# A change to a kernel

A Trainium2 kernel in Tile for eight cores. Each change is traced through the code before it is run; then its result is given, and at the end why.

## The inputs

From the reference program:

~~~python
kernel_name = 'mk_conv_seq_d2_conv_nhwc64_3f072b'
~~~

The reference program's inputs, by name, type and shape, before any split over the cores:

~~~text
x: bfloat16 [2, 256, 64, 64]
L0_conv_w_theta: bfloat16 [128, 256]
L0_conv_b_theta: bfloat16 [128]
L0_conv_w_phi: bfloat16 [128, 256]
L0_conv_b_phi: bfloat16 [128]
L0_conv_w_g: bfloat16 [128, 256]
L0_conv_b_g: bfloat16 [128]
L0_conv_w_out: bfloat16 [256, 128]
L0_conv_b_out: bfloat16 [256]
L1_conv_norm1_g: bfloat16 [256]
L1_conv_norm1_b: bfloat16 [256]
L1_conv_qkv_w: bfloat16 [768, 256]
L1_conv_qkv_b: bfloat16 [768]
L1_conv_rpb_table: bfloat16 [225, 8]
L1_conv_proj_w: bfloat16 [256, 256]
L1_conv_proj_b: bfloat16 [256]
L1_conv_gaze_w: bfloat16 [9, 9, 1, 256]
L1_conv_gaze_b: bfloat16 [256]
L1_conv_norm2_g: bfloat16 [256]
L1_conv_norm2_b: bfloat16 [256]
L1_conv_fc1_w: bfloat16 [1024, 256]
L1_conv_fc1_b: bfloat16 [1024]
L1_conv_fc2_w: bfloat16 [256, 1024]
L1_conv_fc2_b: bfloat16 [256]
~~~

## The kernel

This version passes the check below.

~~~python
import numpy as np
import ml_dtypes
import concourse.bass as bass
from concourse import mybir
from concourse.kernels.custom_comms.mesh import tile_mesh_allgather_device, tile_mesh_alltoall_device
BF = mybir.dt.bfloat16
F32 = mybir.dt.float32
ALU = mybir.AluOpType
AF = mybir.ActivationFunctionType
AX = mybir.AxisListType
GROUPS = [list(range(8))]
UNIT = 904
RATE = 430
SWITCH = 107
LAG = 200
LO, HI = 1e-30, 1e30
def input_shard_spec():
    return {"L1_conv_gaze_w": (None, None, None, ("core_a", "core_b", "hbm"))}
def _perm_tables():
    ident = np.eye(128, dtype=np.float32)
    J = np.zeros((128, 128), np.float32)
    for par in range(2):
        for x in range(64):
            nx, wx = divmod(x, 8)
            J[par * 64 + 63 - (wx * 8 + nx), par * 64 + x] = 1
    return np.stack([ident, J], axis=1).astype(ml_dtypes.bfloat16)
def kernel(tc, ins, outs):
    nc = tc.nc
    with nc.allow_non_contiguous_dma("layout loads"), nc.allow_low_precision("bf16 compute"):
        _Kernel(tc, ins, outs).run()
class _Kernel:
    def __init__(self, tc, ins, outs):
        self.tc, self.nc, self.ins, self.out = tc, tc.nc, ins, outs[0]
    def run(self):
        tc = self.tc
        from contextlib import ExitStack
        with ExitStack() as st:
            P = lambda **k: st.enter_context(tc.tile_pool(**k))
            self.c1 = P(name="c1", bufs=1)
            self.w2 = P(name="w2", bufs=2)
            self.w4 = P(name="w4", bufs=4)
            self.dr = P(name="dr", bufs=1, space=bass.MemoryType.DRAM)
            self.ps = P(name="ps", bufs=2, space=bass.MemoryType.PSUM)
            self.pa = P(name="pa", bufs=1, space=bass.MemoryType.PSUM)
            self.rr = 0
            self.only = None
            self.first = []
            self.tail = False
            self.chains = []
            self.credit = 0.0
            self.now = 0.0
            self.clk = {}
            self.banks = [0.0, 0.0]
            self.used = 0
            self.kv = [[], []]
            self.kvt = [None, None]
            self.a0 = [None, None]
            self.L = [dict(b=0), dict(b=1)]
            PE, ACT, DVE = mybir.EngineType.PE, mybir.EngineType.Activation, mybir.EngineType.DVE
            self.setup_a()
            self.theta(0)
            for _ in self.proj_chunk(0):
                pass
            with tc.manual_schedule(engines={PE, ACT, DVE}):
                self.body()
    def body(self):
        parts = [(0, 0, 4), (0, 4, 2), (0, 6, 2), (1, 0, 4), (1, 4, 2), (1, 6, 2)]
        ev = {k[:2]: dict(done=False, t=0.0) for k in parts}
        pj = self.chain(self.proj_gen())
        sc = self.chain(self.setup_c(), pj)
        po = self.chain(self.proj_own(), pj)
        th = self.chain(self.theta_gen(1), po)
        s00 = self.chain(self.stage1(0, 0, 4), ev[0, 0], sc)
        k00 = self.chain(self.keys_queries(0, 0, 4), s00)
        sd = self.chain(self.setup_d(), sc, th)
        s04 = self.chain(self.stage1(0, 4, 2), ev[0, 4], sc)
        k04 = self.chain(self.keys_queries(0, 4, 2), s04)
        s06 = self.chain(self.stage1(0, 6, 2, send=0), ev[0, 6], sc, s04)
        k06 = self.chain(self.keys_queries(0, 6, 2), s06)
        self.sent = [dict(done=False, t=0.0) for b in range(2)]
        c0 = self.chain(self.conv(0), self.sent[0])
        a0 = self.chain(self.attn(0), k00, k04, k06)
        p0 = [self.chain(self.proj(0, q), a0, c0, pri=1) for q in range(2)]
        s10 = self.chain(self.stage1(1, 0, 4), ev[1, 0], s06, pri=1)
        s14 = self.chain(self.stage1(1, 4, 2), ev[1, 4], s10, pri=0)
        k10 = self.chain(self.keys_queries(1, 0, 4), s10, a0, pri=2)
        s16 = self.chain(self.stage1(1, 6, 2, send=0), ev[1, 6], s10, pri=0)
        k14 = self.chain(self.keys_queries(1, 4, 2), s14, a0, pri=3)
        m0 = [self.chain(self.mlp_h(0, q), ev[1, 6], p0[q], pri=1) for q in range(2)]
        self.first, self.gelus = [s14, *p0, *m0], [*p0, *m0]
        k16 = self.chain(self.keys_queries(1, 6, 2), s16, pri=2)
        a1 = self.chain(self.attn(1), k10, k14, k16, *m0, pri=2)
        c1 = self.chain(self.conv(1), self.sent[1], c0, pri=1)
        for q in range(2):
            self.chain(self.mlp_o(0, q), m0[q], pri=5)
        for q in range(2):
            p = self.chain(self.proj(1, q), a1, c1, pri=0)
            h = self.chain(self.mlp_h(1, q), p, pri=1)
            self.chain(self.mlp_o(1, q), h, pri=2 * q)
        self.stream(parts, ev, {1: [pj], 3: [po, sc, th]})
        self.tail = True
        self.drain()
    def chain(self, gen, *after, pri=0):
        c = dict(gen=gen, after=after, done=False, t=0.0, ready=0.0, last=None, pri=pri, hold=False)
        self.chains.append(c)
        return c
    def able(self, c):
        return all(d["done"] for d in c["after"])
    def start_time(self, c):
        return max([c["ready"]] + [d["t"] for d in c["after"]])
    def advance(self, c, now):
        self.used = 0
        try:
            cost = c["gen"].send(c["last"])
        except StopIteration:
            c["done"] = True
            self.chains.remove(c)
            return 0
        t = now
        tb = None
        for k, v in cost.items():
            if k == "lat":
                t += v
            elif k in ("until", "hold"):
                pass
            elif k == "bg":
                self.clk["pool"] = max(self.clk.get("pool", 0), t) + v
            else:
                if k == "pe" and self.tail:
                    v *= 1.2
                t = max(self.clk.get(k, 0), t) + v
                self.clk[k] = t
                if k != "pe" and tb is None:
                    tb = t
        c["hold"] = cost.get("hold", False)
        for _ in range(self.used):
            self.banks.pop(0)
            self.banks.append(tb or t)
        c["t"] = c["last"] = t
        c["ready"] = cost.get("until", t + LAG)
        return cost.get("pe", 0)
    def step(self, rate):
        self.now += UNIT
        self.credit = min(self.credit + rate, 700.0)
        first = True
        while self.credit > 0:
            for c in self.chains:
                if (self.able(c) and self.start_time(c) <= self.now and self.banks[0] <= self.now + 200
                        and self.clk.get("dve", 0) <= self.now + 1200):
                    break
            else:
                return
            if first:
                self.credit -= SWITCH
            first = False
            self.credit -= self.advance(c, self.now)
    def drain(self, only=None):
        while self.chains:
            cs = [c for c in self.chains if self.able(c) and (only is None or c in only)]
            if not cs:
                break
            t = max(min(self.start_time(c) for c in cs), self.clk.get("pe", 0))
            c = min((c for c in cs if self.start_time(c) <= t), key=lambda c: c["pri"])
            self.keep_warm(self.start_time(c))
            self.advance(c, self.start_time(c))
    def keep_warm(self, until):
        n = int((until - self.clk.get("pe", 0) - 150) / 60)
        if not self.tail or n < 4:
            return
        p = self.ps.tile([128, 512], F32, tag="ox", name="warm")
        for _ in range(min(n, 60)):
            self.nc.tensor.matmul(p[:, 0:128], self.ident, self.ident, start=True, stop=True)
        self.clk["pe"] = until
    def bank(self, dtype=F32):
        if self.only is not None:
            return self.only
        n = 512 if dtype == F32 else 1024
        self.used += 1
        if not self.tail:
            return self.ps.tile([128, n], dtype, tag="ox", name="ox")
        self.rr += 1
        which = self.rr % 3
        if which == 0:
            return self.ps.tile([128, n], dtype, tag="ox", name="ox")
        if which == 1:
            return self.pa.tile([128, n], dtype, tag="acc%d" % (self.rr // 3 % 2), name="oxa")
        return self.ps.tile([128, n], dtype, tag="S", name="oxs")
    def transposes(self, blocks, evac):
        nc = self.nc
        t = self.bank(BF)
        for i, a in enumerate(blocks):
            nc.tensor.transpose(t[:, i * 128:(i + 1) * 128], a, self.ident)
        evac(t[:, :len(blocks) * 128])
    def setup_a(self):
        nc, ins, c1 = self.nc, self.ins, self.c1
        tab = nc.inline_tensor(_perm_tables(), name="permtab")
        pt = c1.tile([128, 2, 128], BF, name="permt")
        nc.scalar.dma_start(out=pt[:], in_=tab[:, :, :])
        self.ident, self.J = pt[:, 0, :], pt[:, 1, :]
        wn = {}
        for nm in ("theta", "phi", "g"):
            wn[nm] = c1.tile([128, 256], BF, name="wn_" + nm)
            nc.scalar.dma_start(out=wn[nm][:], in_=ins["L0_conv_w_" + nm][:, :])
        self.bbc = {}
        for nm in ("theta", "phi"):
            t = c1.tile([128, 128], BF, name="bbc_" + nm)
            nc.scalar.dma_start(out=t[:], in_=ins["L0_conv_b_" + nm][:].partition_broadcast(128))
            self.bbc[nm] = t
        t = c1.tile([128, 1], BF, name="bg")
        nc.scalar.dma_start(out=t[:], in_=ins["L0_conv_b_g"][:].unsqueeze(1))
        self.load_x()
        self.load_w()
        self.setup_b()
        self.mhalf = c1.tile([128, 4], F32, name="mhalf")
        nc.vector.memset(self.mhalf[:], -0.5)
        self.wT = {}
        for nm in ("theta", "phi", "g"):
            wt = c1.tile([128, 2, 128], BF, name="wt_" + nm)
            self.transposes([wn[nm][:, k * 128:(k + 1) * 128] for k in range(2)],
                            lambda p, wt=wt: nc.vector.tensor_copy(wt[:].rearrange("p a b -> p (a b)"), p))
            self.wT[nm] = wt
        self.bg = c1.tile([128, 1], F32, name="bg32")
        nc.vector.tensor_copy(self.bg[:], t[:])
    def load_x(self):
        nc = self.nc
        pid = nc.sync.partition_id()
        xs = self.ins["x"].rearrange("b (k p) h w -> b p k h w", p=128)
        xt = [self.c1.tile([128, 2, 8, 64], BF, name="xo%d" % b) for b in range(2)]
        for k in range(2):
            nc.sync.dma_start(out=xt[0][:, k], in_=xs[0][:, k, bass.ds(pid * 8, 8), :])
        self.xo = [t[:].rearrange("p k h w -> p k (h w)") for t in xt]
        self.xk = []
        xk = self.c1.tile([128, 8, 2, 512], BF, tag="big", name="xk")
        for q in range(8):
            t = xk[:, q]
            nc.sync.dma_start(out=t, in_=xs[0][:, :, q * 8:(q + 1) * 8, :].rearrange("p k h w -> p k (h w)"))
            self.xk.append(t)
        for k in range(2):
            nc.sync.dma_start(out=xt[1][:, k], in_=xs[1][:, k, bass.ds(pid * 8, 8), :])
    def theta(self, b):
        for _ in self.theta_gen(b):
            pass
    def theta_gen(self, b):
        nc = self.nc
        if b == 0:
            self.thT = []
        thT = self.c1.tile([128, 8, 128], BF, name="thT%d" % b)
        self.thT.append(thT)
        xo = self.xo[b]
        for half in range(2):
            p = self.bank()
            for h in range(4):
                for k in range(2):
                    r = half * 4 + h
                    for d in range(2):
                        nc.tensor.matmul(p[d * 64:d * 64 + 64, h * 128:(h + 1) * 128], xo[:, k, r * 64:(r + 1) * 64],
                                         self.wT["theta"][:, k, :], start=(k == 0), stop=(k == 1))
            nc.vector.tensor_tensor(thT[:, half * 4:half * 4 + 4], p[:].rearrange("p (a c) -> p a c", a=4),
                                    self.bbc["theta"][:].unsqueeze(1).to_broadcast([128, 4, 128]), ALU.add)
            yield dict(pe=430, dve=600)
    def keys_values(self, x, ph, g):
        nc = self.nc
        p = self.bank()
        for i in range(4):
            for k in range(2):
                nc.tensor.matmul(p[:, i * 128:(i + 1) * 128], x[:, k, i * 128:(i + 1) * 128],
                                 self.wT["phi"][:, k, :], start=(k == 0), stop=(k == 1))
        nc.vector.tensor_tensor(ph, p[:].rearrange("p (a c) -> p a c", a=4),
                                self.bbc["phi"][:].unsqueeze(1).to_broadcast([128, 4, 128]), ALU.add)
        yield dict(pe=430, dve=600, until=0)
        p = self.bank()
        for k in range(2):
            nc.tensor.matmul(p[:], self.wT["g"][:, k, :], x[:, k, :], start=(k == 0), stop=(k == 1))
        nc.vector.memset(g[:, :, 64:65], 1.0)
        nc.vector.tensor_scalar(g[:, :, 0:64], p[:].rearrange("p (a c) -> p a c", a=8), self.bg[:], None, ALU.add)
        yield dict(pe=430, dve=680, until=0)
    def proj_chunk(self, q):
        if q == 0:
            self.kv0 = self.c1.tile([128, 8, 1032], BF, tag="kv0", name="kv0")
            self.kvt[0] = self.kv0
        kv = self.kv0[:, q]
        ph = kv[:, 0:512].rearrange("p (a c) -> p a c", a=4)
        g = kv[:, 512:1032].rearrange("p (a c) -> p a c", a=8)
        self.kv[0].append((ph, g))
        yield from self.keys_values(self.xk[q], ph, g)
    def proj_gen(self):
        for q in range(1, 8):
            yield from self.proj_chunk(q)
    def proj_own(self):
        own = self.c1.tile([128, 1032], BF, name="kvown")
        yield from self.keys_values(self.xo[1], own[:, 0:512].rearrange("p (a c) -> p a c", a=4),
                                   own[:, 512:1032].rearrange("p (a c) -> p a c", a=8))
        ev = self.c1.tile([128, 8, 1032], BF, tag="big", name="kvall")
        self.kvt[1] = ev
        tile_mesh_allgather_device(self.tc, ev[:], own[:], "R p f -> S p R f", replica_groups=GROUPS)
        for q in range(8):
            self.kv[1].append((ev[:, q, 0:512].rearrange("p (a c) -> p a c", a=4),
                               ev[:, q, 512:1032].rearrange("p (a c) -> p a c", a=8)))
    def stream(self, parts, ev, need):
        nc = self.nc
        units = [(p, u) for p in parts for u in range(32 * p[2] // 4)]
        pend = []
        acc = {}
        def av(p, u, P):
            b, r0, nr = p
            npr = 4 // nr
            if u == 0:
                acc[p] = [self.pa.tile([128, nr, 65], F32, tag="acc%d" % r, name="acc") for r in range(2)]
            for pr in range(npr):
                for j in range(2):
                    h = (u * npr + pr) * 2 + j
                    g = self.kv[b][h // 8][1]
                    for nt in range(nr):
                        for r in range(2):
                            nc.tensor.matmul(acc[p][r][:, nt, :], P[r * 64:(r + 1) * 64, j, (pr * nr + nt) * 128:(pr * nr + nt + 1) * 128],
                                             g[r * 64:(r + 1) * 64, h % 8, :], start=(h == 0 and nt == 0),
                                             stop=(h == 63 and nt == nr - 1), skip_group_check=True)
            if u == 8 * nr - 1:
                self.finish_part(p, acc.pop(p), ev[p[:2]])
        for n, (p, u) in enumerate(units):
            b, r0, nr = p
            npr = 4 // nr
            if u == 0:
                if need.get(parts.index(p)):
                    self.drain(need[parts.index(p)])
                if r0 == 0:
                    self.a0[b] = self.c1.tile([128, 8, 65], F32, name="a0_%d" % b)
                    self.L[b]["oT"] = self.c1.tile([128, 8, 64], BF, name="oT%d" % b)
            rate = 300 if n < 32 else RATE
            S = self.ps.tile([128, 2, 512], F32, tag="S", name="S")
            for pr in range(npr):
                for r in range(2):
                    h = (u * npr + pr) * 2 + r
                    ph = self.kv[b][h // 8][0]
                    nc.tensor.matmul(S[:, r, pr * nr * 128:(pr + 1) * nr * 128], ph[r * 64:(r + 1) * 64, (h % 8) // 2, :],
                                     self.thT[b][r * 64:(r + 1) * 64, r0:r0 + nr].rearrange("p a c -> p (a c)"), start=True, stop=True)
            P = self.w4.tile([128, 2, 512], BF, name="P")
            nc.scalar.activation(P[:].rearrange("p a c -> p (a c)"), S[:].rearrange("p a c -> p (a c)"), AF.Exp)
            pend.append((p, u, P))
            if len(pend) > 2:
                av(*pend.pop(0))
            if not any(q == 8 * o[2] - 1 for o, q, _ in pend[:2]) or n == len(units) - 1:
                self.step(rate)
            else:
                self.now += UNIT
                self.credit += rate
        for it in pend:
            av(*it)
    def finish_part(self, p, acc, event):
        nc = self.nc
        b, r0, nr = p
        rs = slice(r0, r0 + nr)
        a0 = self.a0[b]
        nc.vector.tensor_copy(a0[:, rs], acc[0][:])
        nc.vector.tensor_tensor(a0[:, rs], a0[:, rs], acc[1][:], ALU.add)
        self.normalise(b, rs)
        if r0 == 0:
            self.ok = self.c1.tile([128, 2, 8], BF, tag="ok", name="ok")
        nc.vector.tensor_scalar(self.ok[:, 0, rs], a0[:, rs, 64], LO, None, ALU.is_ge)
        nc.vector.tensor_scalar(self.ok[:, 1, rs], a0[:, rs, 64], HI, None, ALU.is_le)
        event["done"] = True
        event["t"] = self.clk["dve"] = max(self.clk.get("dve", 0), self.now) + 1200
    def normalise(self, b, rs):
        nc = self.nc
        rl = self.w2.tile([128, 8, 1], F32, name="rl")
        nc.vector.reciprocal(rl[:, rs], self.a0[b][:, rs, 64:65])
        nc.vector.tensor_tensor(self.L[b]["oT"][:, rs, :], self.a0[b][:, rs, 0:64],
                                rl[:, rs].to_broadcast([128, rs.stop - rs.start, 64]), ALU.mult)
    def count(self):
        nc = self.nc
        t = self.bank()
        nc.tensor.matmul(t[0:1, 0:16], self.onec[:], self.ok[:].rearrange("p a c -> p (a c)"), start=True, stop=True)
        self.flag = self.c1.tile([1, 1], mybir.dt.int32, tag="flag", name="flag")
        cnt = self.w2.tile([1, 1], F32, name="cnt")
        nc.vector.tensor_reduce(cnt[:], t[0:1, 0:16], AX.X, ALU.add)
        nc.vector.tensor_copy(self.flag[:], cnt[:])
    def guard(self, b):
        tc, nc, c1 = self.tc, self.nc, self.c1
        kv = self.kvt[b]
        for c in list(self.chains):
            while c["hold"] and not c["done"]:
                self.advance(c, self.now)
        val = nc.values_load(self.flag[0:1, 0:1], min_val=0, max_val=2048)
        with tc.If(val < 2048):
            w = self.ps.tile([128, 512], F32, tag="ox", name="gw")
            thr = c1.tile([128, 128], BF, tag="gthr", name="thr")
            m = c1.tile([128, 1], F32, tag="gm", name="m")
            mt = c1.tile([128, 1], F32, tag="gmt", name="mt")
            mb = c1.tile([128, 1], BF, tag="gmb", name="mb")
            mr = c1.tile([1, 128], BF, tag="gmr", name="mr")
            s = c1.tile([128, 65], F32, tag="gs65", name="s65")
            P = c1.tile([128, 512], BF, tag="gP", name="gP")
            kc = c1.tile([128, 1032], BF, tag="gkc", name="kc")
            chunk = lambda q: nc.vector.tensor_copy(kc[:], kv[:, bass.ds(q, 1), :].rearrange("p a c -> p (a c)"))
            with tc.For_i(0, 8) as i:
                nc.vector.tensor_copy(thr[:], self.thT[b][:, bass.ds(i, 1), :].rearrange("p a c -> p (a c)"))
                nc.vector.memset(m[:], -3.0e38)
                nc.vector.memset(s[:], 0.0)
                with tc.For_i(0, 8) as q:
                    chunk(q)
                    for r in range(2):
                        h = slice(r * 64, (r + 1) * 64)
                        nc.tensor.matmul(w[:], thr[h, :], kc[h, 0:512], start=True, stop=True)
                        nc.vector.tensor_reduce(mt[:], w[:], AX.X, ALU.max)
                        nc.vector.tensor_tensor(m[:], m[:], mt[:], ALU.max)
                nc.vector.tensor_scalar(mb[:], m[:], -1.0, None, ALU.mult)
                nc.tensor.matmul(w[0:1, 0:128], mb[:], self.ident, start=True, stop=True)
                nc.vector.tensor_copy(mr[:], w[0:1, 0:128])
                with tc.For_i(0, 8) as q:
                    chunk(q)
                    for r in range(2):
                        h = slice(r * 64, (r + 1) * 64)
                        for a in range(4):
                            o = w[:, a * 128:(a + 1) * 128]
                            nc.tensor.matmul(o, kc[h, a * 128:(a + 1) * 128], thr[h, :], start=(a == 0), stop=False, skip_group_check=True)
                            nc.tensor.matmul(o, self.ones[:], mr[:], start=False, stop=True, skip_group_check=True)
                        nc.scalar.activation(P[:], w[:], AF.Exp)
                        for a in range(4):
                            g = 512 + (2 * a + r) * 65
                            nc.tensor.matmul(w[:, 0:65], P[:, a * 128:(a + 1) * 128], kc[:, g:g + 65], start=(a == 0), stop=(a == 3))
                        nc.vector.tensor_tensor(s[:], s[:], w[:, 0:65], ALU.add)
                nc.vector.tensor_copy(self.a0[b][:, bass.ds(i, 1), :].rearrange("p a c -> p (a c)"), s[:])
            self.normalise(b, slice(0, 8))
            self.only = w
            for r0 in (0, 4):
                for _ in self.stage1(b, r0, 4):
                    pass
            for r0, nr in self.L[b].get("kq", ()):
                for _ in self.keys_queries(b, r0, nr):
                    pass
            self.only = None
    def col(self, name, n):
        t = self.c1.tile([128, n], BF, name="cb_" + name)
        self.nc.sync.dma_start(out=t[:], in_=self.ins[name][:].rearrange("(k p) -> p k", p=128))
        return t
    def bcast(self, name, off, n):
        t = self.c1.tile([128, n], BF, name="bc_" + name)
        self.nc.sync.dma_start(out=t[:], in_=self.ins[name][off:off + n].partition_broadcast(128))
        return t
    def setup_b(self):
        nc, ins, c1 = self.nc, self.ins, self.c1
        dma = nc.sync.dma_start
        self.kbd = [c1.tile([128, 2, 8, 4, 64], BF, name="kbd%d" % b) for b in range(2)]
        self.hmask = c1.tile([128, 4], F32, name="hmask")
        nc.vector.memset(self.hmask[:], 0.0)
        for hh in range(4):
            nc.vector.memset(self.hmask[hh * 32:hh * 32 + 32, hh:hh + 1], 1.0)
        self.kbm = c1.tile([128, 2, 4], F32, name="kbm")
        self.vbd = c1.tile([128, 8, 4, 64], BF, name="vbd")
        nc.gpsimd.memset(self.vbd[:], 0.0)
        self.img = c1.tile([128, 72, 32], BF, name="img")
        nc.gpsimd.memset(self.img[:], 0.0)
        wz = c1.tile([32, 10, 128], BF, name="wz")
        nc.gpsimd.memset(wz[:], 0.0)
        gw = ins["L1_conv_gaze_w"]
        for dy in range(9):
            dma(out=wz[:, dy, 59:68], in_=gw[dy, :, 0, :].rearrange("w c -> c w"))
        wd = self.dr.tile([32, 10, 128], BF, name="wd")
        dma(out=wd[:], in_=wz[:])
        self.TW = c1.tile([128, 160, 64], BF, name="TW")
        wda = wd[:]
        for a in range(2):
            src = bass.AP(wda.tensor, wda.offset + a * 128, [[1, 64], [256, 160], [1, 64]])
            dma(out=self.TW[a * 64:(a + 1) * 64], in_=src)
        tb = c1.tile([8, 225], BF, name="tb")
        dma(out=tb[:], in_=ins["L1_conv_rpb_table"].rearrange("i h -> h i"))
        td = self.dr.tile([8, 225], BF, name="td")
        dma(out=td[:], in_=tb[:])
        bm = c1.tile([128, 8, 64], BF, name="bm")
        tda = td[:]
        te = self.dr.tile([8, 120, 8], BF, name="te")
        dma(out=te[:], in_=bass.AP(tda.tensor, tda.offset, [[1, 8], [15, 120], [1, 8]]))
        tea = te[:]
        for wp in range(2):
            for ny in range(8):
                src = bass.AP(tea.tensor, tea.offset + ny * 8, [[960, 8], [120, 8], [1, 64]])
                dma(out=bm[wp * 64 + ny * 8: wp * 64 + ny * 8 + 8], in_=src)
        self.biasT = c1.tile([128, 8, 64], BF, name="biasT")
        nc.gpsimd.tensor_copy(self.biasT[:], bm[:, :, ::-1])
    def load_w(self):
        nc, ins, c1 = self.nc, self.ins, self.c1
        dma = nc.sync.dma_start
        self.wo = c1.tile([128, 2, 128], BF, tag="hT0", name="wo_n")
        dma(out=self.wo[:], in_=ins["L0_conv_w_out"].rearrange("(k p) c -> p k c", p=128))
        self.qn = c1.tile([128, 6, 256], BF, tag="PT", name="qkv_n")
        dma(out=self.qn[:], in_=ins["L1_conv_qkv_w"].rearrange("(k p) c -> p k c", p=128))
        self.pn = c1.tile([128, 2, 256], BF, tag="x2b0", name="proj_n")
        dma(out=self.pn[:], in_=ins["L1_conv_proj_w"].rearrange("(k p) c -> p k c", p=128))
        self.f1 = c1.tile([128, 8, 256], BF, tag="x1_1", name="fc1_n")
        dma(out=self.f1[:], in_=ins["L1_conv_fc1_w"].rearrange("(k p) c -> p k c", p=128))
        self.f2 = c1.tile([128, 2, 1024], BF, tag="vs1", name="fc2_n")
        dma(out=self.f2[:], in_=ins["L1_conv_fc2_w"].rearrange("(k p) c -> p k c", p=128))
        self.bo = self.bcast("L0_conv_b_out", 0, 256)
        self.pb = c1.tile([1, 256], BF, name="pb")
        dma(out=self.pb[:], in_=ins["L1_conv_proj_b"][:].unsqueeze(0))
        self.onec = c1.tile([128, 1], BF, name="onec")
        nc.vector.memset(self.onec[:], 1.0)
        self.ones = c1.tile([1, 128], BF, name="ones")
        nc.vector.memset(self.ones[:], 1.0)
        self.vb = self.bcast("L1_conv_qkv_b", 512, 256)
        self.cols = {n: self.col(n, k) for n, k in (("L1_conv_norm1_g", 2), ("L1_conv_norm1_b", 2), ("L1_conv_norm2_g", 2),
                                                    ("L1_conv_norm2_b", 2), ("L1_conv_qkv_b", 6), ("L1_conv_gaze_b", 2),
                                                    ("L1_conv_fc1_b", 8), ("L1_conv_fc2_b", 2))}
    def setup_c(self):
        nc, c1 = self.nc, self.c1
        tr = lambda n: dict(pe=54 * n, dve=60 + 65 * n)
        self.woT = c1.tile([128, 256], BF, name="woT")
        self.transposes([self.wo[:, k, :] for k in range(2)], lambda p: nc.vector.tensor_copy(self.woT[:], p))
        yield tr(2)
        self.qkvT = c1.tile([128, 2, 768], BF, name="qkvT")
        for k in range(2):
            self.transposes([self.qn[:, o, k * 128:(k + 1) * 128] for o in range(6)],
                            lambda p, k=k: nc.vector.tensor_copy(self.qkvT[:, k, :], p))
            yield tr(6)
        f = {}
        for n, t in self.cols.items():
            f[n] = c1.tile(list(t.shape), F32, name="cf_" + n)
            nc.vector.tensor_copy(f[n][:], t[:])
        self.g1, self.b1, self.g2, self.b2 = (f["L1_conv_norm%d_%s" % (i, c)] for i in (1, 2) for c in "gb")
        self.qkvb = f["L1_conv_qkv_b"]
        for ch in range(2):
            nc.vector.tensor_scalar(self.kbm[:, ch], self.hmask[:], self.qkvb[:, 2 + ch:3 + ch], None, ALU.mult)
        self.ab = c1.tile([128, 2], F32, name="ab")
        nc.vector.tensor_tensor(self.ab[:], f["L1_conv_gaze_b"][:], self.qkvb[:, 4:6], ALU.add)
        self.f1b, self.f2b = f["L1_conv_fc1_b"], f["L1_conv_fc2_b"]
        yield dict(dve=800)
    def setup_d(self):
        nc, c1 = self.nc, self.c1
        tr = lambda n: dict(pe=54 * n, dve=60 + 65 * n)
        self.projT = c1.tile([128, 2, 256], BF, name="projT")
        self.projTp = c1.tile([128, 2, 256], BF, name="projTp")
        for k in range(2):
            self.transposes([self.pn[:, o, k * 128:(k + 1) * 128] for o in range(2)],
                            lambda p, k=k: nc.vector.tensor_copy(self.projT[:, k, :], p))
            yield tr(2)
            self.transposes([self.pn[:, o, k::2] for o in range(2)],
                            lambda p, k=k: nc.vector.tensor_copy(self.projTp[:, k, :], p))
            yield tr(2)
        self.fc1T = c1.tile([128, 2, 1024], BF, name="fc1T")
        for k in range(2):
            self.transposes([self.f1[:, o, k * 128:(k + 1) * 128] for o in range(8)],
                            lambda p, k=k: nc.vector.tensor_copy(self.fc1T[:, k, :], p))
            yield tr(8)
        self.fc2T = c1.tile([128, 8, 256], BF, name="fc2T")
        for o in range(2):
            self.transposes([self.f2[:, o, k * 128:(k + 1) * 128] for k in range(8)],
                            lambda p, o=o: nc.vector.tensor_copy(self.fc2T[:, :, o * 128:(o + 1) * 128],
                                                                 p.rearrange("p (k c) -> p k c", k=8)))
            yield tr(8)
    def rstd(self, mv, n):
        nc = self.nc
        rs = self.w4.tile([128, 2], F32, name="rs")
        ve = self.w4.tile([128, 2], F32, name="ve")
        nc.vector.tensor_scalar(ve[:, 0:n], mv[:, 0:n, 1], 1e-5, None, ALU.add)
        nc.gpsimd.tensor_tensor(rs[:, 0:n], ve[:, 0:n], self.mhalf[:, 0:n], ALU.pow)
        return rs
    def ln_stats(self, xin):
        nc = self.nc
        n = xin.shape[1]
        st = self.w4.tile([128, 2, 6], F32, name="st")
        mv = self.w4.tile([128, 2, 2], F32, name="mv")
        for t in range(n):
            nc.vector.bn_stats(st[:, t, :], xin[:, t, :])
        for t in range(n):
            nc.vector.bn_aggr(mv[:, t, :], st[:, t, :])
        return mv, self.rstd(mv, n)
    def ln_apply(self, xin, mv, rs):
        nc = self.nc
        n = xin.shape[1]
        xn = self.w4.tile([128, 2, 256], BF, name="xn")
        for t in range(n):
            nc.vector.tensor_scalar(xn[:, t, :], xin[:, t, :], mv[:, t, 0:1], rs[:, t:t + 1], ALU.subtract, ALU.mult)
        return xn
    def channels_psum(self, xn, n):
        nc = self.nc
        p = self.bank(BF)
        for k in range(2):
            for t in range(n):
                o, i = p[:, (k * n + t) * 128:(k * n + t + 1) * 128], xn[:, t, k * 128:(k + 1) * 128]
                if self.only is None:
                    nc.tensor.transpose(o, i, self.ident)
                else:
                    nc.tensor.matmul(o, i, self.ident, start=True, stop=True)
        return p
    def l1_alloc(self, b):
        c1, L = self.c1, self.L[b]
        L["x1"] = c1.tile([128, 4, 256], F32, tag="x1_%d" % b, name="x1")
        L["xT"] = c1.tile([128, 2, 8, 64], BF, name="xT_%d" % b)
        L["xW"] = c1.tile([128, 2, 8, 8, 8], BF, name="xW_%d" % b)
        L["qT"] = c1.tile([128, 2, 8, 8, 8], BF, name="qT_%d" % b)
        L["vs"] = [(0, c1.tile([128, 8, 8, 32], BF, tag="vs%d" % b, name="vs"))]
        L["vr"] = {}
    def stage1(self, b, r0, nr, send=None):
        nc, L = self.nc, self.L[b]
        if "xT" not in L:
            self.l1_alloc(b)
        xo, oT, xT, xW, qT = self.xo[b], L["oT"][:].rearrange("p a c -> p (a c)"), L["xT"], L["xW"], L["qT"]
        t0, n = r0 // 2, nr // 2
        rows = slice(r0, r0 + nr)
        p = self.bank()
        for i in range(n):
            sl = slice((t0 + i) * 128, (t0 + i + 1) * 128)
            nc.tensor.matmul(p[:, i * 256:(i + 1) * 256], oT[:, sl], self.woT[:], start=True, stop=False, skip_group_check=True)
            for k in range(2):
                nc.tensor.matmul(p[:, i * 256 + k * 128:i * 256 + (k + 1) * 128], xo[:, k, sl], self.ident,
                                 start=False, stop=(k == 1), skip_group_check=True)
        x1 = L["x1"][:, t0:t0 + n]
        nc.vector.tensor_tensor(x1, p[:, 0:n * 256].rearrange("p (a c) -> p a c", a=n),
                                self.bo[:].unsqueeze(1).to_broadcast([128, n, 256]), ALU.add)
        mv, rs = self.ln_stats(x1)
        if send is not None and self.only is None:
            self.count()
        yield dict(pe=214 * n, dve=170 + 640 * n, pool=500)
        xn = self.ln_apply(x1, mv, rs)
        yield dict(dve=330 * n)
        p = self.channels_psum(xn, n)
        for k in range(2):
            nc.vector.tensor_scalar(xT[:, k, rows].rearrange("p r (w n) -> p r n w", w=8),
                                    p[:, k * n * 128:(k + 1) * n * 128].rearrange("p (r n w) -> p r n w", r=nr, n=8),
                                    self.g1[:, k:k + 1], self.b1[:, k:k + 1], ALU.mult, ALU.add)
        yield dict(pe=108 * n, dve=120 + 270 * n)
        for rp in range(r0, r0 + nr, 2):
            p = self.bank()
            for i in range(2):
                for k in range(2):
                    for d in range(2):
                        nc.tensor.matmul(p[d * 64:d * 64 + 64, i * 256:(i + 1) * 256], xT[:, k, rp + i, :],
                                         self.qkvT[:, k, 512:768], start=(k == 0), stop=(k == 1))
            off, vs = [v for v in L["vs"] if v[0] <= rp][-1]
            nc.vector.tensor_tensor(vs[:, :, rp - off:rp - off + 2, :].rearrange("p j r c -> p r j c"),
                                    p[:].rearrange("p (r j c) -> p r j c", r=2, j=8),
                                    self.vb[:].rearrange("p (j c) -> p j c", j=8).unsqueeze(1).to_broadcast([128, 2, 8, 32]), ALU.add)
            if rp == r0:
                for k in range(2):
                    nc.gpsimd.tensor_copy(xW[:, k, :, rows, :].rearrange("p n r w -> p r w n"),
                                          xT[:, k, rows].rearrange("p r (w n) -> p r w n", w=8))
            yield dict(pe=430, dve=600, bg=1130 * n if rp == r0 else 0, until=0)
        if self.only is None:
            L["rows"] = L.get("rows", 0) + nr
        if send is not None:
            for c in self.first if b else ():
                while not c["done"] if c in self.gelus else L["rows"] < 8:
                    self.advance(c, self.start_time(c))
            self.guard(b)
            self.exchange_v(b, 0)
            self.sent[b].update(done=True, t=max(self.clk["dve"], self.now))
    def keys_queries(self, b, r0, nr):
        nc, L = self.nc, self.L[b]
        xT, qT = L["xT"], L["qT"]
        rows = slice(r0, r0 + nr)
        if self.only is None:
            L.setdefault("kq", []).append((r0, nr))
        c = nr * 64
        for ch in range(2):
            p = self.bank()
            for k in range(2):
                nc.tensor.matmul(p[:, 0:c], self.qkvT[:, k, 256 + ch * 128:256 + (ch + 1) * 128], xT[:, k, rows].rearrange("p r x -> p (r x)"),
                                 start=(k == 0), stop=(k == 1))
            pv = p[:, 0:c].rearrange("p (r w n) -> p r w n", r=nr, w=8)
            kb = self.kbd[b][:, ch].rearrange("p n h (r w) -> p h r w n", r=8)
            for hh in range(4):
                if self.tail and hh % 2:
                    nc.scalar.activation(kb[:, hh, rows], pv, AF.Identity, scale=self.hmask[:, hh:hh + 1], bias=self.kbm[:, ch, hh:hh + 1])
                else:
                    nc.vector.tensor_scalar(kb[:, hh, rows], pv, self.qkvb[:, 2 + ch:3 + ch], self.hmask[:, hh:hh + 1], ALU.add, ALU.mult)
            yield dict(pe=c, dve=240 + 4 * c if not self.tail else 120 + 2 * c, until=0)
            p = self.bank()
            for k in range(2):
                nc.tensor.matmul(p[:, 0:c], self.qkvT[:, k, ch * 128:(ch + 1) * 128], xT[:, k, rows].rearrange("p r x -> p (r x)"),
                                 start=(k == 0), stop=(k == 1))
            nc.vector.tensor_scalar(qT[:, ch, :, rows, :].rearrange("p n r w -> p r w n"),
                                    p[:, 0:c].rearrange("p (r w n) -> p r w n", r=nr, w=8),
                                    self.qkvb[:, ch:ch + 1], 4.0, ALU.add, ALU.mult)
            yield dict(pe=c, dve=60 + c, until=0)
    def exchange_v(self, b, i):
        L = self.L[b]
        off, vs = L["vs"][i]
        nr = vs.shape[2]
        vr = self.c1.tile([128, 8, nr * 32], BF, tag="vr%d" % i, name="vr")
        tile_mesh_alltoall_device(self.tc, vr[:], vs[:].rearrange("p j r c -> p j (r c)"), replica_groups=GROUPS, stream="v")
        L["vr"][i] = (off, nr, vr)
    def image(self, b, i):
        nc = self.nc
        off, nr, vr = self.L[b]["vr"][i]
        v = vr[:].rearrange("p y (r c) -> p r y c", r=nr)
        f0 = 4 + off * 8
        for h in range(2):
            o = self.img[h * 64:h * 64 + 64, f0 - h:f0 - h + nr * 8, :].rearrange("p (r y) c -> p r y c", r=nr)
            (nc.gpsimd if self.tail and h else nc.vector).tensor_copy(o, v[h * 64:h * 64 + 64])
    def conv(self, b):
        nc, c1, L = self.nc, self.c1, self.L[b]
        gs = c1.tile([128, 8, 16, 8], BF, name="gs")
        yield dict(lat=2300 if self.tail else 3500)
        for i in range(len(L["vs"])):
            self.image(b, i)
        yield dict(dve=600, lat=1000) if self.tail else dict(dve=1200)
        for q in range(2):
            p = self.bank()
            for cp in range(8):
                for d in range(5):
                    for par in range(2):
                        c = (q * 8 + cp) * 2 + par
                        nc.tensor.matmul(p[par * 64:par * 64 + 64, cp * 64:(cp + 1) * 64], self.TW[:, c * 5 + d, :],
                                         self.img[:, 2 * d:2 * d + 64, c], start=(d == 0), stop=(d == 4), skip_group_check=True)
                if cp in (1, 3, 5):
                    yield dict(pe=540, until=0, hold=True)
            nc.vector.tensor_copy(gs[:, :, q * 8:q * 8 + 8, :].rearrange("p y c r -> p c r y"),
                                  p[:].rearrange("p (c r y) -> p c r y", c=8, r=8))
            yield dict(pe=540, dve=600)
        gr = c1.tile([128, 8, 128], BF, name="gr")
        tile_mesh_alltoall_device(self.tc, gr[:], gs[:].rearrange("p y c r -> p y (c r)"), replica_groups=GROUPS, stream="g")
        yield dict(lat=3500)
        gzT = c1.tile([128, 2, 8, 64], BF, name="gzT")
        L["gzT"] = gzT
        grv = gr[:].rearrange("p j (c r) -> p r (j c)", r=8)
        p = self.bank(BF)
        for r in range(8):
            nc.tensor.transpose(p[:, r * 128:(r + 1) * 128], grv[:, r, :], self.J)
        nc.vector.tensor_copy(gzT[:].rearrange("p a r x -> p r a x"), p[:].rearrange("p (r a x) -> p r a x", r=8, a=2))
        yield dict(pe=432, dve=1100)
    def attn_v(self, b, wp):
        nc, xW = self.nc, self.L[b]["xW"]
        p = self.bank()
        for i in range(2):
            w = wp * 2 + i
            for k in range(2):
                for d in range(2):
                    nc.tensor.matmul(p[d * 64:d * 64 + 64, i * 256:(i + 1) * 256], xW[:, k, w].rearrange("p r x -> p (r x)"),
                                     self.qkvT[:, k, 512:768], start=(k == 0), stop=(k == 1))
        for par in range(2):
            s = slice(par * 64, par * 64 + 64)
            o = self.vbd[s, wp * 2:wp * 2 + 2, :, par * 32:par * 32 + 32]
            i = p[s].rearrange("p (w h a d) -> p w h a d", w=2, h=4, a=2)[:, :, :, par, :]
            if self.tail:
                nc.scalar.activation(o, i, AF.Identity)
            else:
                nc.vector.tensor_copy(o, i)
    def attn_s(self, b, wp):
        nc, qT = self.nc, self.L[b]["qT"][:].rearrange("p c n r w -> p c (n r w)")
        p = self.bank()
        nc.tensor.matmul(p[:], self.ident, self.biasT[:].rearrange("p h m -> p (h m)"), start=True, stop=False, skip_group_check=True)
        for i in range(2):
            w = wp * 2 + i
            for ch in range(2):
                nc.tensor.matmul(p[i * 64:(i + 1) * 64, ch * 256:(ch + 1) * 256], qT[:, ch, w * 64:(w + 1) * 64],
                                 self.kbd[b][:, ch, w].rearrange("p h m -> p (h m)"), start=False, stop=True, skip_group_check=True)
        p3 = p[:].rearrange("p (h m) -> p h m", h=8)
        mx = self.w4.tile([128, 8, 1], F32, name="mx")
        nc.vector.tensor_reduce(mx[:], p3, AX.X, ALU.max)
        sb = self.w2.tile([128, 8, 64], F32, name="sb")
        nc.vector.tensor_tensor(sb[:], p3, mx[:].to_broadcast([128, 8, 64]), ALU.subtract)
        return sb
    def attn_e(self, sb):
        nc = self.nc
        pe = self.w2.tile([128, 8, 64], BF, name="pe")
        self.last_exp = nc.scalar.activation(pe[:], sb[:], AF.Exp)
        return pe
    def attn_n(self, pe):
        nc = self.nc
        l = self.w4.tile([128, 8, 1], F32, name="l")
        nc.vector.tensor_reduce(l[:], pe[:], AX.X, ALU.add)
        rl = self.w4.tile([128, 8, 1], F32, name="rlw")
        nc.vector.reciprocal(rl[:], l[:])
        pn = self.w4.tile([128, 8, 64], BF, name="pn")
        nc.gpsimd.tensor_tensor(pn[:], pe[:], rl[:].to_broadcast([128, 8, 64]), ALU.mult)
        return pn
    def attn_t(self, PT, pns, wp):
        nc = self.nc
        pt = self.bank(BF)
        for j in range(2):
            for hp in range(4):
                o = j * 512 + hp * 128
                nc.tensor.transpose(pt[:, o:o + 128], pns[wp + j][:, hp * 2:hp * 2 + 2, :].rearrange("p h m -> p (h m)"), self.ident)
        o = PT[:, wp:wp + 2].rearrange("p a h n -> p (a h n)")
        if self.tail:
            nc.scalar.activation(o, pt[:], AF.Identity)
        else:
            nc.vector.tensor_copy(o, pt[:])
    def attn(self, b):
        nc, c1, L = self.nc, self.c1, self.L[b]
        PT = c1.tile([128, 4, 4, 128], BF, name="PT")
        sb, pe, pn, ts, te, tn = {}, {}, {}, {}, {}, {}
        for i in range(6):
            if i < 4:
                sb[i] = self.attn_s(b, i)
                ts[i] = yield dict(pe=430, dve=1200, until=ts.get(i - 1, 0))
            if 0 <= i - 1 < 4:
                pe[i - 1] = self.attn_e(sb[i - 1])
                te[i - 1] = yield dict(act=480, until=0)
            if i < 4:
                self.attn_v(b, i)
                yield dict(pe=430, **{"act" if self.tail else "dve": 800}, until=te.get(i - 2, 0))
            else:
                yield dict(until=te[i - 2])
            if 0 <= i - 2 < 4:
                pn[i - 2] = self.attn_n(pe[i - 2])
                tn[i - 2] = yield dict(dve=700, pool=1100, until=tn.get(1, 0) if i == 4 else ts.get(i, 0))
            if i == 4:
                self.attn_t(PT, pn, 0)
                yield dict(pe=432, **{"act" if self.tail else "dve": 1100}, until=te[3])
        yield dict(until=tn[3])
        self.attn_t(PT, pn, 2)
        yield dict(pe=432, **{"act" if self.tail else "dve": 1100})
        aT = c1.tile([128, 2, 512], BF, name="aT")
        L["aT"] = aT
        for ch in range(2):
            p = self.bank()
            for w in range(8):
                for e in range(2):
                    hp = ch * 2 + e
                    o = p[e * 64:e * 64 + 64, :].rearrange("p (y n x) -> p n y x", y=8, n=8)[:, w]
                    nc.tensor.matmul(o, self.vbd[:, w, hp, :], PT[:, w // 2, hp, (w % 2) * 64:(w % 2) * 64 + 64],
                                     start=(w == 0), stop=(w == 7), skip_group_check=True)
            if self.tail and ch:
                nc.scalar.activation(aT[:, ch, :], p[:], AF.Identity, bias=self.ab[:, ch:ch + 1])
            else:
                nc.vector.tensor_scalar(aT[:, ch, :], p[:], self.ab[:, ch:ch + 1], None, ALU.add)
            yield dict(pe=216, **{"act" if self.tail else "dve": 600}, until=0)
        yield {}
    def proj(self, b, tp):
        nc, L = self.nc, self.L[b]
        if "hT" not in L:
            L["hT"] = self.c1.tile([128, 2, 512], BF, name="hT%d" % b)
            L["x2b"] = self.c1.tile([128, 4, 256], BF, name="x2b%d" % b)
        hT, x2b = L["hT"], L["x2b"]
        p = self.bank()
        for i in range(2):
            t = tp * 2 + i
            o = p[:, i * 256:(i + 1) * 256]
            for k in range(2):
                nc.tensor.matmul(o, L["aT"][:, k, t * 128:(t + 1) * 128], self.projT[:, k, :], start=(k == 0), stop=False)
            nc.tensor.matmul(o, self.ones[:], self.pb[:], start=False, stop=False)
            for k in range(2):
                nc.tensor.matmul(o, L["gzT"][:, k, 2 * t:2 * t + 2, :].rearrange("p r x -> p (r x)"), self.projTp[:, k, :], start=False, stop=(k == 1))
            if i == 0:
                yield dict(pe=535, until=0, hold=True)
        x2 = self.w2.tile([128, 2, 256], F32, name="x2")
        nc.vector.tensor_tensor(x2[:], p[:].rearrange("p (a c) -> p a c", a=2), L["x1"][:, tp * 2:tp * 2 + 2, :], ALU.add)
        mv, rs = self.ln_stats(x2[:])
        nc.gpsimd.tensor_copy(x2b[:, tp * 2:tp * 2 + 2], x2[:])
        yield dict(pe=535, dve=1450, pool=600)
        hn = self.ln_apply(x2[:], mv, rs)
        yield dict(dve=660)
        p = self.channels_psum(hn, 2)
        for k in range(2):
            nc.vector.tensor_scalar(hT[:, k, tp * 256:(tp + 1) * 256], p[:, k * 256:(k + 1) * 256], self.g2[:, k:k + 1], self.b2[:, k:k + 1],
                                    ALU.mult, ALU.add)
        yield dict(pe=216, dve=660)
    def mlp_h(self, b, tp):
        nc, c1, L = self.nc, self.c1, self.L[b]
        sl = slice(tp * 256, (tp + 1) * 256)
        if not hasattr(self, "G"):
            self.G = c1.tile([128, 2, 2, 8, 256], BF, tag="kv0", name="G")
        G = self.G[:, b, tp]
        for o in range(0, 8, 2):
            p = self.bank()
            for e in range(2):
                for k in range(2):
                    nc.tensor.matmul(p[:, e * 256:(e + 1) * 256], self.fc1T[:, k, (o + e) * 128:(o + e + 1) * 128], L["hT"][:, k, sl],
                                     start=(k == 0), stop=(k == 1))
            for e in range(2):
                nc.scalar.activation(G[:, o + e, :], p[:, e * 256:(e + 1) * 256], AF.Gelu, bias=self.f1b[:, o + e:o + e + 1])
            yield dict(pe=430, act=720, until=0)
    def mlp_o(self, b, tp):
        nc, c1, L = self.nc, self.c1, self.L[b]
        G = self.G[:, b, tp]
        y = c1.tile([128, 2, 256], BF, tag="y%d" % tp, name="y")
        for ch in range(2):
            p = self.bank()
            for t in range(2):
                nc.tensor.matmul(p[:, t * 128:(t + 1) * 128], L["x2b"][:, tp * 2 + t, ch * 128:(ch + 1) * 128], self.ident,
                                 start=(t == 0), stop=False, skip_group_check=True)
            for o in range(8):
                nc.tensor.matmul(p[:, 0:256], self.fc2T[:, o, ch * 128:(ch + 1) * 128], G[:, o, :],
                                 start=False, stop=(o == 7), skip_group_check=True)
                if o == 3:
                    yield dict(pe=535, until=0, hold=True)
            nc.vector.tensor_scalar(y[:, ch, :], p[:, 0:256], self.f2b[:, ch:ch + 1], None, ALU.add)
            if "ev" not in L:
                L["ev"] = c1.tile([128, 2, 2, 8, 256], BF, tag="big", name="ev")
            ev = L["ev"][:, tp, ch]
            tile_mesh_allgather_device(self.tc, ev, y[:, ch, :], "R p f -> S p R f", replica_groups=GROUPS, stream="y%d" % ch)
            dst = self.out[b, ch * 128:(ch + 1) * 128].rearrange("c (r t h) w -> c t r (h w)", t=2, h=4)[:, tp]
            nc.sync.dma_start(out=dst, in_=ev)
            yield dict(pe=430, dve=340, until=0)
~~~

## The check

Each version is built for the chip and then run in the instruction-level simulator with its race detector on. The run must end, and the outputs must be finite and agree with the reference within bounds. A version can fail by a data race, a semaphore race, a deadlock, NaN or inf, wrong values, a read of memory that it has not written, or a refusal by the build. The simulator fills memory that was never written with NaN and refuses most reads of bytes that still belong to an earlier tile. Tile gives a tile its slot at its first write; tiles of one tag take their slots in the order in which the code first writes them, while other ready work may be reordered; a deadlock over slots is found when the kernel is built. The race detector takes semaphore waits and drains, with what follows from them, as order. Queue order serves between TensorE's matmuls and transposes, except in the row-tile case below; on another engine it does not order a compute instruction's write after an earlier compute instruction's read, whatever the distance. It also counts as data races, when nothing orders them, two engines on one PSUM bank and 32-partition quadrant, reads included; two matmuls from different row tiles of one tiling mode into one bank and quadrant; and two Pool instructions in which different Q7 cores both read or both write the same 16 partitions, the cores being counted from each operand's start partition. A wait on an engine's compute instruction covers its earlier compute instructions. Most reads of SBUF or PSUM bytes last written under another tensor's name are refused, padding included.

## Change 1, to the kernel above

~~~diff
--- before.py
+++ after.py
@@ -79,20 +79,22 @@
         k06 = self.chain(self.keys_queries(0, 6, 2), s06)
         self.sent = [dict(done=False, t=0.0) for b in range(2)]
         c0 = self.chain(self.conv(0), self.sent[0])
-        a0 = self.chain(self.attn(0), k00, k04, k06)
+        v0 = self.chain(self.attn_values(0), s06)
+        a0 = self.chain(self.attn(0), k00, k04, k06, v0)
         p0 = [self.chain(self.proj(0, q), a0, c0, pri=1) for q in range(2)]
         s10 = self.chain(self.stage1(1, 0, 4), ev[1, 0], s06, pri=1)
         s14 = self.chain(self.stage1(1, 4, 2), ev[1, 4], s10, pri=0)
-        k10 = self.chain(self.keys_queries(1, 0, 4), s10, a0, pri=2)
+        k10 = self.chain(self.keys_queries(1, 0, 4), s10, pri=2)
         s16 = self.chain(self.stage1(1, 6, 2, send=0), ev[1, 6], s10, pri=0)
-        k14 = self.chain(self.keys_queries(1, 4, 2), s14, a0, pri=3)
+        k14 = self.chain(self.keys_queries(1, 4, 2), s14, pri=2)
         m0 = [self.chain(self.mlp_h(0, q), ev[1, 6], p0[q], pri=1) for q in range(2)]
         self.first, self.gelus = [s14, *p0, *m0], [*p0, *m0]
+        v1 = self.chain(self.attn_values(1), s16, a0, pri=2)
         k16 = self.chain(self.keys_queries(1, 6, 2), s16, pri=2)
-        a1 = self.chain(self.attn(1), k10, k14, k16, *m0, pri=2)
+        a1 = self.chain(self.attn(1), k10, k14, k16, v1, *m0, pri=2)
         c1 = self.chain(self.conv(1), self.sent[1], c0, pri=1)
         for q in range(2):
-            self.chain(self.mlp_o(0, q), m0[q], pri=5)
+            self.chain(self.mlp_o(0, q), m0[q], a1, c1, pri=5)
         for q in range(2):
             p = self.chain(self.proj(1, q), a1, c1, pri=0)
             h = self.chain(self.mlp_h(1, q), p, pri=1)
@@ -776,6 +778,10 @@
             nc.scalar.activation(o, pt[:], AF.Identity)
         else:
             nc.vector.tensor_copy(o, pt[:])
+    def attn_values(self, b):
+        for i in range(4):
+            self.attn_v(b, i)
+            yield dict(pe=800, **{"act" if self.tail else "dve": 600}, until=0)
     def attn(self, b):
         nc, c1, L = self.nc, self.c1, self.L[b]
         PT = c1.tile([128, 4, 4, 128], BF, name="PT")
@@ -787,11 +793,7 @@
             if 0 <= i - 1 < 4:
                 pe[i - 1] = self.attn_e(sb[i - 1])
                 te[i - 1] = yield dict(act=480, until=0)
-            if i < 4:
-                self.attn_v(b, i)
-                yield dict(pe=430, **{"act" if self.tail else "dve": 800}, until=te.get(i - 2, 0))
-            else:
-                yield dict(until=te[i - 2])
+            yield dict(until=te.get(i - 2, 0))
             if 0 <= i - 2 < 4:
                 pn[i - 2] = self.attn_n(pe[i - 2])
                 tn[i - 2] = yield dict(dve=700, pool=1100, until=tn.get(1, 0) if i == 4 else ts.get(i, 0))
~~~

### Trace

1. The diff, in order.
 - `v0 = self.chain(self.attn_values(0), s06)` and the added `v0` in `a0`: when `vbd` is filled from `xW_0`.
 - `k10` and `k14` lose `a0`, and `k14` goes from priority 3 to 2: when `kbd[1]` and `qT_1` are written.
 - `v1` after `s16, a0`, and `a1` also waits for `v1`: the second fill of the single `vbd`.
 - `mlp_o(0, q)` now also waits for `a1, c1`: tags `y0`, `y1`, and tag `big` through `L["ev"]`.
 - `attn_values`: four trips of `attn_v`, one bank each, costs 800/600.
 - `attn`: the `attn_v` call is gone, leaving one yield in its place.

2. Does v0 read `xW_0` before it is complete? `xW` is written in `if rp == r0:` of each part. v0 waits for s06, and s06 waits for s04. s00 is not named, but it becomes able 32 units before s06 and stands earlier in the list that `step` scans, so it is finished first. s06 also contains `self.guard(0)`, so v0 is issued after any repair of `xW`. Tile orders the Pool write before the matmul read. Closed.

3. Is `vbd` overwritten while attn(0) still reads it? There is one `vbd`, its zero blocks memset once. v1 is created with `a0` in its `after`, and a0's last `vbd` matmuls are issued before a0 is done. Tile tracks the write after read. attn(1) reads `vbd` only after v1. Inside `attn_v` the bank is taken, filled and drained within one trip, so no `hold` is needed for the guard. Closed.

4. May k10 and k14 run before a0? They write `kbd[1]` and `qT_1`, both allocated per batch, while attn(0) reads `kbd[0]` and `qT_0`. Each appends to `L["kq"]` at its first advance, so `guard(1)` replays those already begun. The parts it replays are the ones whose stage1 is complete. Closed.

5. Does the attn loop without the else branch keep its keys? At i = 0 and 1, `te.get(-2, 0)` and `te.get(-1, 0)` give 0. At i = 2, `te[0]` exists, set at i = 1. At i = 5, `te[3]` was set at i = 4. `tn[3]` is set at i = 5. No key is missing.

6. Are a0 and c0 still done when s16 force-advances `p0`? v0 now counts 3200 of credit instead of 1720. About 62 units remain after s06, at 430 less 107 each: near 20000. The work behind s06 (k06, v0, a0, c0, p0, s10, s14, k10, k14) is near 18000, and a0 stands ahead of the later ones in the list. Closed with some room.

7. Tag `big` has one slot: `xk`, `kvall`, then `ev` of batch 0 and `ev` of batch 1. All writes of batch 0's `ev` must precede the first write of batch 1's, since the slot is released only after all accessors. Do the priorities guarantee that? `mlp_o(0, q)` has priority 5, `mlp_o(1, 0)` has 0. Previously the former was able once `m0[q]` was done, and filled the waits of c1 (2300, 3500). Now it becomes able at the same moment as `proj(1, q)`. Hence the `drain` order must be run by hand.

8. Time 0 is when a1 and c1 are both done. PE costs carry the factor 1.2. Names: p0, p1 = proj(1,·); h0, h1 = mlp_h(1,·); o0, o1 = mlp_o(0,·); n0 = mlp_o(1,0).
 - p0 takes two steps: PE 1284, DVE 2734, Pool 3334, ready 3534. p1 takes two steps: PE 2568, DVE 4184, ready 4984.
 - Only o0 and o1 are ready. o0 step 1: PE 3210. o0 step 2 makes batch 0's `ev`: PE 3726, DVE 4524.
 - p0 `ln_apply`: DVE 5184, ready 5384. o0 steps 3 and 4: PE 4884, DVE 5524. o1 step 1: PE 5526.
 - p0 transposes: PE 5785, DVE 6445, ready 6645. p1 `ln_apply`: DVE 7105, ready 7305.
 - o1 step 2: PE 6301. o1 step 3, the first half of ch = 1: PE 6943.

9. At 6943 p0 finishes and h0, priority 1, beats o1. h0's steps yield `until=0`, so it stays ready. p1's transposes come between, then h0 ends at PE 9266 with its ACT time at 10394. h1 runs at priority 1 to 10814. There n0, start 10394 and priority 0, is taken for its first step, then its second. That second step executes `L["ev"] = c1.tile(... tag="big")` and gathers into it.

10. At that point o1 has one step left: `ev = L["ev"][:, tp, ch]` with tp = 1, ch = 1 of batch 0, its gather and its output DMA. Does a small shift of the clocks change this? A start of PE at 200 through `keep_warm` would move every figure alike. A DVE clock well ahead would allow one more filler step.

11. Consequence: batch 1's `ev` needs the slot of batch 0's `ev`, whose release depends on an access written later in the code. PE, ACT and DVE are in manual order, and n0's matmuls and `y` writes do not themselves touch the new `ev`, so o1's last `y` can still be computed. Its gather, however, uses `stream="y1"`, on which n0's ch = 1 gather into the blocked `ev` comes first. The gather's body is not printed; if a stream runs its gathers in code order, as eight matching cores would need, a cycle closes: slot, stream, slot.

12. Steps 2 to 6 close; `vbd` is safe through v1's wait on a0. The interleaving of the two `ev` tiles in step 9 is the one fault, resting on the drain arithmetic and on stream order. It would be met at the build, as a deadlock over the slot of `big`. The forecast is a deadlock, with a remaining chance that the clocks or an unordered stream let it through.

Verdict before the run: it deadlocks (chance of passing: 27 in 100).

### Result

The version deadlocked.

~~~text
concourse.bass_interp.DeadlockException: Deadlock detected!
Tile ev_5520 (needed by I-5541, InstRemoteDMABroadcastHostgenTriggerAnt from custom_comms/mesh.py::135) is waiting for a slot of tag 'big' of pool 'c1' (bufs=1); all of that tag's slots are held by ev_5382.
Tile y_5566 (needed by I-5578, InstTensorScalarPtr from kernel.py::880) is waiting for a slot of tag 'y1' of pool 'c1' (bufs=1); all of that tag's slots are held by y_5414.
If the tiles on a line above must be live at the same time, raise bufs= for their tag or give some of them another tag.
Core 0, ins I-5525, InstRemoteDMABroadcastHostgenTriggerAnt from custom_comms/mesh.py::144 deadlocked waiting for instruction I-5522, InstRemoteDMABroadcastHostgenTriggerAnt from custom_comms/mesh.py::135 to complete in instruction I-5525
Core 0, ins I-5526, InstRemoteWaitInc from custom_comms/mesh.py::156 deadlocked waiting for instruction I-5525, InstRemoteDMABroadcastHostgenTriggerAnt from custom_comms/mesh.py::144 to complete in instruction I-5526
Core 0, ins I-5526, InstRemoteWaitInc from custom_comms/mesh.py::156 deadlocked waiting for instruction I-5522, InstRemoteDMABroadcastHostgenTriggerAnt from custom_comms/mesh.py::135 to start in instruction I-5526
Core 0, ins I-5527, InstDMACopy from kernel.py::886 deadlocked waiting for instruction I-5526, InstRemoteWaitInc from custom_comms/mesh.py::156 to complete in instruction I-5527
Core 0, ins I-5544, InstRemoteDMABroadcastHostgenTriggerAnt from custom_comms/mesh.py::144 deadlocked waiting for instruction I-5541, InstRemoteDMABroadcastHostgenTriggerAnt from custom_comms/mesh.py::135 to complete in instruction I-5544
Core 0, ins I-5545, InstRemoteWaitInc from custom_comms/mesh.py::156 deadlocked waiting for instruction I-5544, InstRemoteDMABroadcastHostgenTriggerAnt from custom_comms/mesh.py::144 to complete in instruction I-5545
[cut]
~~~

## Trying a fix

Steps 9 to 11 found it. `ev_5520`, batch 1's tile of tag `big`, waits at I-5541 (stream `y1`) for `ev_5382` of batch 0, whose last gather is written later, behind it. `y_5566` of `mlp_o(1, 1)` waits likewise for `y_5414`. Batch 1's output chains must therefore wait for both of batch 0's.

~~~diff
--- before.py
+++ after.py
@@ -94,10 +94,9 @@
         a1 = self.chain(self.attn(1), k10, k14, k16, v1, *m0, pri=2)
         c1 = self.chain(self.conv(1), self.sent[1], c0, pri=1)
-        for q in range(2):
-            self.chain(self.mlp_o(0, q), m0[q], a1, c1, pri=5)
+        o0 = [self.chain(self.mlp_o(0, q), m0[q], a1, c1, pri=5) for q in range(2)]
         for q in range(2):
             p = self.chain(self.proj(1, q), a1, c1, pri=0)
             h = self.chain(self.mlp_h(1, q), p, pri=1)
-            self.chain(self.mlp_o(1, q), h, pri=2 * q)
+            self.chain(self.mlp_o(1, q), h, *o0, pri=2 * q)
         self.stream(parts, ev, {1: [pj], 3: [po, sc, th]})
         self.tail = True
~~~

Every access to batch 0's `ev` and `y` is now written before batch 1's, whatever the clocks say, so slot and stream agree. No tile is added, and the order up to the first step of `mlp_o(1, 0)` is unchanged; a bank held by `mlp_o(0, 1)` is resumed after fewer other banks than before. The remaining risk is a race in the moved `attn_v` or early `keys_queries`, which the deadlock would have hidden; Tile tracks those tiles. Chance of passing: 87 in 100.

The patched version passed the check.

The run confirms that no slot cycle is left and that the moved `attn_v` and `keys_queries` bring no race on the paths that it ran; the patched version was not run on a chip. The patch cures the fault and gives up the overtaking of `mlp_o(0, q)` by `mlp_o(1, q)`. "must therefore wait" is too strong: by the same reasoning a separate slot for batch 1's `ev`, if SBUF has room for it, would also break the cycle. The edges on `o0` were not tested one by one.

## Why change 1 failed

Rule, from the message and Tile's slot behaviour: `big` has one slot, so batch 1's `ev` cannot be written until every access to batch 0's is done. An access that is written later in the code and queues behind that write closes a cycle. That the stream `y1` is the queue is likely; the gather's body is not printed.

Before the change, `mlp_o(0, q)` waited only for `m0[q]`, so it could fill the gaps before `a1` and `c1` finished.

On a chip. The build stops while the instructions are being ordered, so no program exists and nothing reaches a chip.

The trace in hindsight. Steps 7 to 11 decided it: two `ev` tiles in one slot, with one step of `mlp_o(0, 1)` left over. The clock figures of steps 8 and 9 recompute (3534, 4984, 6943, 9266, 10394, 10814). The ids agree: 5547 to 5565 have room for exactly one `mlp_h` step and that leftover step before `y_5566`.

Step 11 rested on a guess about stream order; that the message names I-5541, which by the same count is a second-half gather on `y1`, agrees with it without proving it. Step 11 did not mention that `y_5566` would also wait, on tag `y1`. The result settles the doubt in step 12 over drifting clocks.

The patched version keeps the waits on `a1` and `c1` and the shared slot of `big`; its order between the batches rests on chain dependencies and no longer on priorities.

To carry over. When a change adds waits to a chain that fills a single-slot tag, run the scheduler's priorities by hand and check that no access to the old tile has to wait behind the first write of the next tile of that tag, through an engine's fixed order or, as is likely here, a shared stream. Writing every access to the old tile first is the simple way to be sure.
